# Earlier input projection and convolution for the second chunk, run in the idle scan PSUM banks

A Trainium2 kernel in raw Bass, reviewed for correctness before it was run.

## The reference

~~~python
import numpy as np
import jax
import jax.numpy as jnp
def _softmax(x, axis=-1):
    return jax.nn.softmax(x, axis=axis)
def _gelu(x):
    return jax.nn.gelu(x, approximate=True)
def _silu(x):
    return jax.nn.silu(x)
def _sigmoid(x):
    return jax.nn.sigmoid(x)
def _layernorm(x, axis=-1, eps=1e-05):
    m = jnp.mean(x, axis=axis, keepdims=True)
    v = jnp.var(x, axis=axis, keepdims=True)
    return (x - m) / jnp.sqrt(v + eps)
def _scatter_add(tgt, idx, src, axis=0):
    return tgt.at[idx].add(src)
def _segment_sum(src, seg, n):
    return jax.ops.segment_sum(src, seg, n)
kernel_name = 'mk_sandwich_d1_jaxref_r4_c40fd2'
def setup_inputs(seed: int=0):
    np.random.seed(seed)
    _w = jnp.asarray
    def _L0_attn_setup():
        import jax, jax.numpy as jnp
        import numpy as np
        D, E, N, D_DELTA, D_CONV = (512, 1024, 16, 128, 4)
        B_SZ, L = (1, 512)
        EPS = 1e-05
        def _silu(x):
            return x * jax.nn.sigmoid(x)
        key = jax.random.key(seed)
        ks = jax.random.split(key, 16)
        s = lambda k, shape, scale: jax.random.normal(k, shape, dtype=jnp.float32) * scale
        return {'resid': s(ks[0], (B_SZ, L, D), 1.0), 'norm_w': jnp.ones((D,), jnp.float32), 'W_skip': s(ks[1], (D, E), D ** (-0.5)), 'W_in': s(ks[2], (D, E), D ** (-0.5)), 'conv_w': s(ks[3], (D_CONV, 1, E), D_CONV ** (-0.5)), 'conv_b': s(ks[4], (E,), 0.02), 'W_delta_1': s(ks[5], (E, D_DELTA), E ** (-0.5)), 'W_delta_2': s(ks[6], (D_DELTA, E), D_DELTA ** (-0.5)), 'b_delta_2': s(ks[7], (E,), 0.02), 'W_B': s(ks[8], (E, N), E ** (-0.5)), 'W_C': s(ks[9], (E, N), E ** (-0.5)), 'A_log': s(ks[10], (E, N), 0.5), 'W_D': jnp.ones((E,), jnp.float32), 'W_out': s(ks[11], (E, D), E ** (-0.5))}
    _L0_attn_in = _L0_attn_setup()
    def _L0_ffn_setup():
        import jax, jax.numpy as jnp
        import numpy as np
        TOP_K = 8
        key = jax.random.key(seed)
        k1, k2, k3 = jax.random.split(key, 3)
        B, S, H, E = (4, 1024, 512, 64)
        hidden_states = jax.random.normal(k1, (B, S, H), dtype=jnp.float32)
        router_weight = jax.random.normal(k2, (E, H), dtype=jnp.float32)
        router_bias = jnp.zeros((E,), dtype=jnp.float32)
        expert_bias = jax.random.normal(k3, (E, H), dtype=jnp.float32) * 0.1
        return {'hidden_states': hidden_states, 'router_weight': router_weight, 'router_bias': router_bias, 'expert_bias': expert_bias}
    _L0_ffn_in = _L0_ffn_setup()
    _d = {'L0_attn_resid': _L0_attn_in['resid'], 'L0_attn_norm_w': _L0_attn_in['norm_w'], 'L0_attn_W_skip': _L0_attn_in['W_skip'], 'L0_attn_W_in': _L0_attn_in['W_in'], 'L0_attn_conv_w': _L0_attn_in['conv_w'], 'L0_attn_conv_b': _L0_attn_in['conv_b'], 'L0_attn_W_delta_1': _L0_attn_in['W_delta_1'], 'L0_attn_W_delta_2': _L0_attn_in['W_delta_2'], 'L0_attn_b_delta_2': _L0_attn_in['b_delta_2'], 'L0_attn_W_B': _L0_attn_in['W_B'], 'L0_attn_W_C': _L0_attn_in['W_C'], 'L0_attn_A_log': _L0_attn_in['A_log'], 'L0_attn_W_D': _L0_attn_in['W_D'], 'L0_attn_W_out': _L0_attn_in['W_out'], 'L0_ffn_router_weight': _L0_ffn_in['router_weight'], 'L0_ffn_router_bias': _L0_ffn_in['router_bias'], 'L0_ffn_expert_bias': _L0_ffn_in['expert_bias']}
    _x0 = _d['L0_attn_resid']
    _d['L0_attn_resid'] = jax.random.normal(jax.random.fold_in(jax.random.key(seed), 1), (2, 2048, 512), dtype=_x0.dtype)
    del _x0
    return _d
def reference(L0_attn_resid, L0_attn_norm_w, L0_attn_W_skip, L0_attn_W_in, L0_attn_conv_w, L0_attn_conv_b, L0_attn_W_delta_1, L0_attn_W_delta_2, L0_attn_b_delta_2, L0_attn_W_B, L0_attn_W_C, L0_attn_A_log, L0_attn_W_D, L0_attn_W_out, L0_ffn_router_weight, L0_ffn_router_bias, L0_ffn_expert_bias):
    def _L0_attn_ref(resid, norm_w, W_skip, W_in, conv_w, conv_b, W_delta_1, W_delta_2, b_delta_2, W_B, W_C, A_log, W_D, W_out):
        import jax, jax.numpy as jnp
        import numpy as np
        D, E, N, D_DELTA, D_CONV = (512, 1024, 16, 128, 4)
        B_SZ, L = (1, 512)
        EPS = 1e-05
        def _silu(x):
            return x * jax.nn.sigmoid(x)
        resid_norm = resid * jax.lax.rsqrt(jnp.mean(resid * resid, axis=-1, keepdims=True) + EPS) * norm_w
        skip = resid_norm @ W_skip
        x_in = resid_norm @ W_in
        conv = jax.lax.conv_general_dilated(x_in, conv_w, window_strides=(1,), padding=[(D_CONV - 1, 0)], dimension_numbers=('NWC', 'WIO', 'NWC'), feature_group_count=E)
        x = _silu(conv + conv_b)
        delta = jax.nn.softplus(x @ W_delta_1 @ W_delta_2 + b_delta_2)
        Bm = x @ W_B
        Cm = x @ W_C
        A = -jnp.exp(A_log)
        def step(h, inp):
            d_l, B_l, C_l, x_l = inp
            A_bar = jnp.exp(d_l[:, :, None] * A)
            h = h * A_bar + (d_l * x_l)[:, :, None] * B_l[:, None, :]
            y_l = jnp.einsum('ben,bn->be', h, C_l)
            return (h, y_l)
        h0 = jnp.zeros((resid.shape[0], E, N), x.dtype)
        xs = (jnp.swapaxes(delta, 0, 1), jnp.swapaxes(Bm, 0, 1), jnp.swapaxes(Cm, 0, 1), jnp.swapaxes(x, 0, 1))
        _, ys = jax.lax.scan(step, h0, xs)
        y = jnp.swapaxes(ys, 0, 1)
        y_apply_D = y + x * W_D
        y_skip = y_apply_D * _silu(skip)
        return resid + y_skip @ W_out
    def _L0_ffn_ref(hidden_states, router_weight, router_bias, expert_bias):
        import jax, jax.numpy as jnp
        import numpy as np
        TOP_K = 8
        B, S, H = hidden_states.shape
        flat = hidden_states.reshape(B * S, H)
        logits = jnp.einsum('th,eh->te', flat, router_weight) + router_bias
        scores = jax.nn.softmax(logits, axis=-1)
        topk_w, topk_idx = jax.lax.top_k(scores, TOP_K)
        gathered_bias = expert_bias[topk_idx]
        out = flat * jnp.sum(topk_w, axis=-1, keepdims=True) + jnp.einsum('tk,tkh->th', topk_w, gathered_bias)
        return out.reshape(B, S, H)
    x = L0_attn_resid
    x = x + _layernorm(_L0_attn_ref(_layernorm(x, axis=-1), L0_attn_norm_w, L0_attn_W_skip, L0_attn_W_in, L0_attn_conv_w, L0_attn_conv_b, L0_attn_W_delta_1, L0_attn_W_delta_2, L0_attn_b_delta_2, L0_attn_W_B, L0_attn_W_C, L0_attn_A_log, L0_attn_W_D, L0_attn_W_out), axis=-1)
    x = x + _layernorm(_L0_ffn_ref(_layernorm(x, axis=-1), L0_ffn_router_weight, L0_ffn_router_bias, L0_ffn_expert_bias), axis=-1)
    return x
_drawn_inputs = setup_inputs
def setup_inputs(seed=0):
    import zlib
    import numpy as np
    out = dict(_drawn_inputs(seed))
    spreads = {'L0_attn_norm_w': (1.0, 0.2), 'L0_attn_W_D': (1.0, 0.2), 'L0_ffn_router_bias': (0.0, 2.0)}
    factors = {'L0_attn_conv_b': 5.701, 'L0_attn_b_delta_2': 22.238}
    for name, (base, spread) in spreads.items():
        noise = np.random.default_rng([zlib.crc32(name.encode()), seed]).standard_normal(out[name].shape)
        drawn = base * np.exp(spread * noise) if base else spread * noise
        out[name] = jnp.asarray(drawn.astype(out[name].dtype))
    for name, factor in factors.items():
        out[name] = (out[name] * factor).astype(out[name].dtype)
    return out
~~~

## The kernel before

This version passed the check below.

Parts that the change does not touch are left out, as marked.

~~~python
import concourse.bass as bass
from concourse import mybir
from contextlib import ExitStack
P = 128
D = 512
E = 1024
N = 16
DELTA = 128
TAPS = 4
EXPERTS = 64
TOP = 8
BATCH, LEN = 2, 2048
EPS = 1e-5
T = 256
CHUNKS = BATCH * LEN // T
PER_BATCH = LEN // T
TB = T // P
KD = D // P
ET = E // P
HALF = ET // 2
PAIRS = ET // 2
SLOTS = 32
SPAN = 2 * T
SB = SPAN // P
QE = 2 * P
STAGES_PER_BATCH = LEN // SPAN
FIRST = -3
KEPT = 6
NORMED = 8
LBC = DELTA + 2 * N
class Signal:
    def __init__(self, nc, stack, name, job, per, unit=1):
        self.sem = stack.enter_context(nc.semaphore(name))
# ... lines 34 to 52 left out
class Chain:
    def __init__(self, nc, stack, name):
        self.sem, self.count = stack.enter_context(nc.semaphore(name)), 0
    def link(self, engine, instruction):
        self.count += 1
        instruction.then_inc(self.sem, 1)
        engine.wait_ge(self.sem, self.count)
def jobs_of(i):
    ahead = {"norm": i + 3, "prep": i + 2, "scan": i, "gate": i - 1, "mix": i - 2, "route": i - 3}
    return tuple(job for job, chunk in ahead.items() if 0 <= chunk < CHUNKS)
PLAIN_SLOTS = (0, 2, 4, 7, 10, 13, 18, 22, 25, 29)
TURNED_SLOTS = tuple(s for s in range(SLOTS) if s not in PLAIN_SLOTS)
TAPPED = (-5, 1, 6, 10)
def turned_u(s):
    return s in TURNED_SLOTS
def before(slots, s):
    return s // SLOTS * len(slots) + sum(n < s % SLOTS for n in slots)
def build(nc, resid, norm_w, w_skip, w_in, conv_w, conv_b, w_delta_1, w_delta_2, b_delta_2, w_b, w_c, a_log,
          w_d, w_out, router_w, router_b, expert_b, out):
    F32 = mybir.dt.float32
    ALU, ACT, AX = mybir.AluOpType, mybir.ActivationFunctionType, mybir.AxisListType
    x_rows = resid.rearrange("b l d -> (b l) d")
    out_rows = out.rearrange("b l d -> (b l) d")
    tiles = lambda w: w.rearrange("(k p) n -> p k n", p=P)
    w_in_tiles, w_skip_tiles = tiles(w_in), tiles(w_skip)
    bc_dram = nc.dram_tensor("bc_dram", [2, 2 * N, SPAN], F32).ap()
    delta_dram = nc.dram_tensor("delta_dram", [2, P, ET, SPAN], F32).ap()
    dx_dram = nc.dram_tensor("dx_dram", [2, P, ET, SPAN], F32).ap()
    x_dram = nc.dram_tensor("x_dram", [2, P, ET, SPAN], F32).ap()
    rnt_dram = nc.dram_tensor("rnt_dram", [NORMED, P, KD, T], F32).ap()
    y_dram = nc.dram_tensor("y_dram", [2, 2, PAIRS, P, TB, QE], F32).ap()
    jobs = [jobs_of(i) for i in range(FIRST, CHUNKS + 3)]
    sec = Section(jobs)
    due = sec.due
    with ExitStack() as stack:
        def sb(name, *shape):
            return stack.enter_context(nc.sbuf_tensor(name, list(shape), F32))
# ... lines 90 to 93 left out
        neg_a = sb("neg_a", P, ET, N)
        taps, cbias = sb("taps", P, ET, TAPS), sb("cbias", P, ET)
        bdelta, dskip, nw = sb("bdelta", P, ET), sb("dskip", P, ET), sb("nw", P, KD)
        rbias, ones = sb("rbias", 1, EXPERTS), sb("ones", 1, P)
# ... lines 98 to 101 left out
        kept = sb("kept", P, KEPT, 4, TB)
        edge, tail = sb("edge", P, ET, TAPS - 1), sb("tail", P, ET, TAPS - 1)
        hv = sb("hv", P, 2, 2, T)
        x = sb("x", P, ET, T)
# ... lines 106 to 129 left out
        bank = stack.enter_context(nc.psum_tensor("bank", [P, 2, SPAN], F32))
        y_sum = stack.enter_context(nc.psum_tensor("y_sum", [P, SB, QE], F32))
        mixed, routed = (stack.enter_context(nc.psum_tensor(n, [P, 512], F32)) for n in ("mixed", "routed"))
        pair_banks = [stack.enter_context(nc.psum_tensor(f"pair_bank{n}", [P, 512], F32)) for n in range(2)]
# ... lines 134 to 193 left out
        loads, a_ready, diag_made, ident_made, router_in, router_turned, vectors_ready, constants_made = (
            stack.enter_context(nc.semaphore(n)) for n in
# ... lines 196 to 198 left out
        router_rows = x1[0:EXPERTS, 0, :]
        vector_rows = h2[0:KD + (TAPS + 3) * ET, 0, 0:P]
        vectors = [norm_w, conv_b, b_delta_2, w_d] + [conv_w[k, 0] for k in range(TAPS)]
        small_loads, row = [(router_rows, router_w)], 0
        for v in vectors:
# ... lines 204 to 209 left out
        with nc.Block() as block:
# ... lines 211 to 229 left out
            def _(act):
# ... lines 231 to 235 left out
                for to, scale in ((nw[:], 1.0), (cbias[:], 0.5), (bdelta[:], 1.0), (dskip[:], 1.0)):
                    nc.scalar.activation(to, turned[:, at:at + to.shape[1]], ACT.Copy, scale=scale)
                    at += to.shape[1]
                nc.scalar.activation(taps[:], turned[:, at:at + TAPS * ET].rearrange("p (k e) -> p e k", k=TAPS),
                                     ACT.Copy, scale=0.5).then_inc(vectors_ready, 1)
            @block.vector
# ... lines 242 to 247 left out
                pe.wait_ge(ident_made, 2)
                for k in range(KD):
                    nc.tensor.transpose(mixed[:, k * EXPERTS:(k + 1) * EXPERTS],
                                        router_rows[:, k * P:(k + 1) * P], ident[0:EXPERTS, 0:EXPERTS])
                nc.tensor.transpose(pair_banks[0][:, 0:vector_rows.shape[0]], vector_rows,
                                    ident[0:vector_rows.shape[0], 0:vector_rows.shape[0]]).then_inc(router_turned, 1)
        nc.all_engine_barrier(sem_only=True)
        def pair_bank(p):
            return pair_banks[p % 2]
        def dx_bank(k):
            return routed if k else pair_banks[1]
        def per_block(ap):
            return ap.rearrange("(b p) d -> p b d", p=P)
        def rows(chunk):
            return per_block(x_rows[chunk * T:(chunk + 1) * T, :])
        def slot_of(t, s):
            t, s = t + s // SLOTS, s % SLOTS
            return (t, s) if 0 <= t < len(jobs) and "scan" in jobs[t] else None
        def place(t, s):
            chunk = FIRST + t
            quarter = chunk % 2 * 2 + s // N
            return chunk // 2, quarter, s % N, s // N, chunk * SLOTS + s
        def prepared(t, half):
            return (FIRST + t) // 2 * 2 + half - 2 - FIRST
        def at(step, slot):
            return [(t, slot + (step - t) * SLOTS) for t in (step - 1, step, step + 1) if 0 <= t < len(jobs)]
        with nc.Block() as block:
            @block.sync
            def _(sp):
# ... lines 277 to 345 left out
                def load_acc(t, p):
                    if not (0 <= t < len(jobs) and "mix" in jobs[t]):
                        return
                    chunk = FIRST + t - 2
                    scanned = chunk // 2 * 2 + p // 2 - FIRST
                    if v := due(sp, y_stored, scanned, p % 2 + 1):
                        sp.wait_ge(y_stored.sem, v)
# ... lines 353 to 356 left out
                def store_y(t, k):
# ... lines 358 to 362 left out
                    for p in (quarter % 2, ):
                        if v := due(sp, acc_loaded[p], 2 * stage - FIRST - 1, 2):
                            sp.wait_ge(acc_loaded[p].sem, v)
                    sp.dma_start(y_dram[stage % 2, :, quarter].rearrange("h p b e -> p h b e"),
                                 y_out[:].rearrange("p (h b) e -> p h b e", h=2)).then_inc(y_stored.sem, 16)
                for step in range(-1, len(jobs) + 1):
                    odd = (FIRST + step) % 2
                    for slot in range(SLOTS):
                        if slot == 1:
                            load_quarter(step, 1)
                        if slot == 4:
                            load_x(step, 1)
                        if slot == (26 if odd else 17):
                            load_quarter(step + 1, 0)
                        if slot == (27 if odd else 20):
                            load_x(step + 1, 0)
                        if slot == 19:
# ... lines 380 to 399 left out
                        for t, s in at(step, slot):
                            jobs_now, i = jobs[t], FIRST + t
                            side, half = (i + 2) // 2 % 2, i % 2
                            part = slice(half * T, (half + 1) * T)
# ... lines 404 to 407 left out
                            if "gate" in jobs_now and s == 25:
                                if v := due(sp, rnt_stored, t - 4, 1):
                                    sp.wait_ge(rnt_stored.sem, v)
                                if v := due(sp, skip_done, t, PAIRS):
                                    sp.wait_ge(skip_done.sem, v)
                                sp.dma_start(rnt_gate[:], rnt_dram[(i - 1) % NORMED]).then_inc(gate_rnt_loaded.sem, 16)
                            if "mix" in jobs_now and s == 20:
                                if v := due(sp, x1_ready, t, 1):
                                    sp.wait_ge(x1_ready.sem, v)
                                sp.dma_start(xp[:], rows(i - 2)).then_inc(xp_loaded.sem, 16)
                            if "prep" in jobs_now:
                                for p in range(PAIRS):
                                    if s == TAPPED[p] + 6:
                                        if v := due(sp, x_ready, t, p + 1):
                                            sp.wait_ge(x_ready.sem, v)
                                        if v := due(sp, xq_loaded, t - 1, 2):
                                            sp.wait_ge(xq_loaded.sem, v)
                                        sp.dma_start(x_dram[side, :, 2 * p:2 * p + 2, part], x[:, 2 * p:2 * p + 2]).then_inc(
                                            x_stored[p % 2].sem, 16)
                                if s == 20:
                                    if v := due(sp, bc_ready, t, 1):
                                        sp.wait_ge(bc_ready.sem, v)
# ... lines 430 to 598 left out
            def _(act):
                def scaled(to, of, scale, bias):
                    return nc.scalar.activation(to, of, ACT.Identity, bias=bias, scale=scale)
                def decay(t, s, q):
# ... lines 603 to 606 left out
                    if v := due(act, delta_loaded[k], t, 1):
                        act.wait_ge(delta_loaded[k].sem, v)
                    if turned_u(s):
                        if v := due(act, scan_done, t, 2 * (s - 2)):
                            act.wait_ge(scan_done.sem, v)
                        to = operand[:, number % 3, q]
                    else:
                        if v := due(act, scan_done, t, 2 * (s - 1) + q + 1):
                            act.wait_ge(scan_done.sem, v)
                        to = bank[:, q]
                    et = 2 * quarter + q
                    nc.scalar.activation(to, delta_q[:, k, q], ACT.Exp,
                                         scale=neg_a[:, et, n:n + 1]).then_inc(exp_ready.sem, 1)
                def make_ut(t, s, pair):
                    if not (now := slot_of(t, s)):
                        return
                    t, s = now
                    stage, _, n, k, _ = place(t, s)
                    if not turned_u(s):
                        return
                    j = before(TURNED_SLOTS, s)
                    if v := due(act, dxt_ready, t, 2 * k + pair + 1):
                        act.wait_ge(dxt_ready.sem, v)
                    if v := due(act, lbc_ready, prepared(t, pair), 1):
                        act.wait_ge(lbc_ready.sem, v)
                    if v := due(act, ut_turned, t, 2 * j - 2):
                        act.wait_ge(ut_turned.sem, v)
                    for b in (2 * pair, 2 * pair + 1):
                        last = nc.scalar.activation(u_t[:, j % 2, b], dx_t[:, k, b], ACT.Copy,
                                                    scale=lbc[:, stage % 2, b, DELTA + n:DELTA + n + 1])
                    if pair:
                        last.then_inc(ut_ready.sem, 1)
                def take_dxt(t, k, pair):
                    if not slot_of(t, 0):
                        return
                    if v := due(act, dxt_turned, t, 2 * k + pair + 1):
                        act.wait_ge(dxt_turned.sem, v)
                    nc.scalar.activation(dx_t[:, k, 2 * pair:2 * pair + 2].rearrange("p b e -> p (b e)"), dx_bank(k)[:],
                                         ACT.Copy).then_inc(dxt_ready.sem, 1)
                def take_y(t, k):
# ... lines 647 to 650 left out
                    if v := due(act, y_stored, t, k):
                        act.wait_ge(y_stored.sem, v)
                    for pair in range(2):
                        part = slice(2 * pair, 2 * pair + 2)
                        nc.scalar.activation(y_out[:, part], y_sum[:, part], ACT.Copy,
                                             scale=0.5).then_inc(y_read.sem, 1)
# ... lines 657 to 659 left out
                for step in range(-1, len(jobs) + 1):
                    for slot in range(SLOTS):
# ... lines 662 to 669 left out
                        for t, s in at(step, slot):
                            jobs_now, i = jobs[t], FIRST + t
                            if "norm" in jobs_now:
                                if s == 6:
# ... lines 674 to 684 left out
                                    if v := due(act, rnt_stored, t - 1, 1):
                                        act.wait_ge(rnt_stored.sem, v)
                                    for j in range(2):
                                        last = nc.scalar.activation(rnt[:, k + j, :],
                                                                    mixed[:, j * T:(j + 1) * T],
                                                                    ACT.Copy, scale=nw[:, k + j:k + j + 1])
                                    last.then_inc(rnt_ready.sem, 1)
                            if "prep" in jobs_now:
                                for p in range(PAIRS):
                                    if s == TAPPED[p] + 4:
                                        if v := due(act, conv_done, t, 2 * p + 2):
                                            act.wait_ge(conv_done.sem, v)
                                        if v := due(act, x_ready, t, p - 1):
                                            act.wait_ge(x_ready.sem, v)
                                        if v := due(act, tail_ready, t, p + 1):
                                            act.wait_ge(tail_ready.sem, v)
                                        nc.scalar.activation(pair_bank(p)[:],
                                                             hv[:, p % 2].rearrange("p e t -> p (e t)"),
                                                             ACT.Tanh).then_inc(th_ready.sem, 1)
                                for p in range(PAIRS):
                                    if s == TAPPED[p]:
                                        if v := due(act, in_done, t, 2 * p + 2):
                                            act.wait_ge(in_done.sem, v)
                                        if v := due(act, x_ready, t, p - 1):
                                            act.wait_ge(x_ready.sem, v)
                                        for e in range(2):
                                            et = 2 * p + e
                                            last = scaled(hv[:, p % 2, e, TAPS - 1:],
                                                          pair_bank(p)[:, e * T + TAPS - 1:(e + 1) * T],
                                                          taps[:, et, TAPS - 1:TAPS], cbias[:, et:et + 1])
                                        last.then_inc(xin_ready.sem, 1)
                                    if s == (21, 21, 24, 24)[p]:
                                        if v := due(act, z_done, t, p + 1):
                                            act.wait_ge(z_done.sem, v)
                                        if v := due(act, delta_stored[p // 2], t - 1, 1):
                                            act.wait_ge(delta_stored[p // 2].sem, v)
                                        for e in range(2):
                                            et = 2 * p + e
                                            last = nc.scalar.activation(delta[:, et, :], pair_bank(p)[:, e * T:(e + 1) * T],
                                                                        ACT.Softplus, bias=bdelta[:, et:et + 1])
                                        last.then_inc(delta_ready.sem, 1)
# ... lines 726 to 732 left out
                                if s == 19:
                                    if v := due(act, lbc_turned, t, 1):
                                        act.wait_ge(lbc_turned.sem, v)
                                    if v := due(act, z_done, t - 1, PAIRS):
                                        act.wait_ge(z_done.sem, v)
                                    if v := due(act, eb_done, t - 1, TB):
# ... lines 739 to 744 left out
                            if "mix" in jobs_now:
                                for p in range(PAIRS):
                                    if s == 3 * p + 16:
                                        if v := due(act, skip_done, t, p + 1):
# ... lines 749 to 819 left out
            def _(dve):
# ... lines 821 to 831 left out
                def scan(t, s):
# ... lines 833 to 840 left out
                    for q in range(2):
                        et = 2 * quarter + q
                        if v := due(dve, exp_ready, t, 2 * s + q + 1):
                            dve.wait_ge(exp_ready.sem, v)
                        first, second = bank[:, q], operand[:, number % 3, q]
                        if turned_u(s):
                            if v := due(dve, ut_turned, t, 2 * before(TURNED_SLOTS, s) + q + 1):
                                dve.wait_ge(ut_turned.sem, v)
                            first, second = second, first
                        start = 0.0 if stage % STAGES_PER_BATCH == 0 else carry[:, n // 2, carry_place(number - 2 * SLOTS), et:et + 1]
                        nc.vector.tensor_tensor_scan(h[:, number % 3, q], first, second, start, ALU.mult,
                                                     ALU.add).then_inc(scan_done.sem, 1)
                def carry_place(number):
                    return number % 2 ^ (number // 2 * 2 % 3 == 2)
                def save_carries(t, s):
# ... lines 856 to 861 left out
                    first = number % 3
                    both = h[:, 0:3:2] if first == 2 else h[:, first:first + 2]
                    copied(carry[:, n // 2, :, 2 * quarter:2 * quarter + 2],
                           both[:, :, :, SPAN - 1]).then_inc(carry_saved.sem, 1)
                for step in range(-1, len(jobs) + 1):
                    for slot in range(SLOTS):
# ... lines 868 to 871 left out
                        for t, s in at(step, slot):
                            jobs_now, i = jobs[t], FIRST + t
                            if "norm" in jobs_now and s == -8:
                                if v := due(dve, x_loaded, t, 1):
                                    dve.wait_ge(x_loaded.sem, v)
                                if v := due(dve, s_ready, t - 1, 1):
                                    dve.wait_ge(s_ready.sem, v)
                                moments(xn, mvx, var_x)
                            if "prep" in jobs_now:
                                for p in range(PAIRS):
                                    if s == TAPPED[p] + 4:
                                        if v := due(dve, th_ready, t, p + 1):
                                            dve.wait_ge(th_ready.sem, v)
                                        if v := due(dve, dx_ready, t - 1, 2):
                                            dve.wait_ge(dx_ready.sem, v)
                                        if v := due(dve, lbc_done, t - 1, 1):
                                            dve.wait_ge(lbc_done.sem, v)
                                        for stored in x_stored:
                                            if v := due(dve, stored, t - 1, 2):
                                                dve.wait_ge(stored.sem, v)
                                        nc.vector.scalar_tensor_tensor(
                                            out=x[:, 2 * p:2 * p + 2, :].rearrange("p e t -> p (e t)"),
                                            in0=pair_bank(p)[:], scalar=1.0,
                                            in1=hv[:, p % 2].rearrange("p e t -> p (e t)"), op0=ALU.add,
                                            op1=ALU.mult).then_inc(x_ready.sem, 1)
                                for p in range(PAIRS):
                                    if s in (TAPPED[p], TAPPED[p] + 2):
                                        e = (s - TAPPED[p]) // 2
                                        et = 2 * p + e
                                        row, halo = hv[:, p % 2, e], edge[:, et]
                                        got = pair_bank(p)[:, e * T:(e + 1) * T]
                                        if v := due(dve, xin_ready, t, p + 1):
                                            dve.wait_ge(xin_ready.sem, v)
                                        if v := due(dve, edge_ready, t - 1, 1):
                                            dve.wait_ge(edge_ready.sem, v)
                                        def weighed(to, of, k, onto):
                                            return nc.vector.scalar_tensor_tensor(
                                                out=to, in0=of, scalar=taps[:, et, k:k + 1], in1=onto, op0=ALU.mult,
                                                op1=ALU.add)
                                        width = TAPS - 1
                                        if (i + 2) % PER_BATCH == 0:
                                            halo = cbias[:, et:et + 1].to_broadcast([P, width])
                                        link(weighed(row[:, 0:width], got[:, 0:width], width, halo))
                                        if e:
                                            pair = pair_bank(p).rearrange("p (e t) -> p e t", e=2)
                                            copied(tail[:, 2 * p:2 * p + 2], pair[:, :, T - width:]).then_inc(
                                                tail_ready.sem, 1)
                                        for k in range(TAPS - 1):
                                            reach = TAPS - 1 - k
                                            last = weighed(row[:, reach:], got[:, 0:T - reach], k, row[:, reach:])
                                            if k < TAPS - 2:
                                                link(last)
                                        last.then_inc(conv_done.sem, 1)
                            if "mix" in jobs_now:
                                for p in range(PAIRS):
                                    if s == 3 * p + 16:
                                        if v := due(dve, thg_ready, t, p + 1):
# ... lines 929 to 1007 left out
            def _(pe):
# ... lines 1009 to 1024 left out
                def add_turned(to, of, start, stop):
                    return matmul(to, lhsT=of, rhs=ident[:], is_transpose=True, start=start, stop=stop,
                                  skip_group_check=True)
                def add_y(t, s, pair):
                    if not (now := slot_of(t, s)):
                        return
# ... lines 1031 to 1052 left out
                    if pair:
                        last.then_inc(hc_read.sem, 1)
                def turn_dx(t, k, pair):
                    if not slot_of(t, 0):
                        return
                    if v := due(pe, dx_loaded[k], t, 1):
                        pe.wait_ge(dx_loaded[k].sem, v)
                    if v := due(pe, dxt_ready, t, 2 * k + pair):
                        pe.wait_ge(dxt_ready.sem, v)
                    if k:
                        for read, step in ((gate_ready, t - 1), (o_ready, t - 1)):
                            if v := due(pe, read, step, read.per):
                                pe.wait_ge(read.sem, v)
                    else:
                        if v := due(pe, delta_ready, t - 1, PAIRS):
                            pe.wait_ge(delta_ready.sem, v)
                    for b in range(2):
                        for q in range(2):
                            last = transpose(dx_bank(k)[:, (2 * b + q) * P:(2 * b + q + 1) * P],
                                             dx_q[:, k, q, (2 * pair + b) * P:(2 * pair + b + 1) * P], ident[:])
                    last.then_inc(dxt_turned.sem, 1)
                def side_work(step, slot, late):
                    if (slot, late) in ((28, 0), (29, 1)):
                        turn_dx(step + 1, 0, late)
                    if late and slot in (9, 11):
                        turn_dx(step, 1, slot // 11)
                    for t, s in at(step, slot):
                        jobs_now, i = jobs[t], FIRST + t
                        if "route" in jobs_now:
                            if s in (26, 28) and late:
                                b = (s - 26) // 2
                                if v := due(pe, h2_ready, t, b + 1):
                                    pe.wait_ge(h2_ready.sem, v)
                                if v := due(pe, gate_ready, t, PAIRS):
                                    pe.wait_ge(gate_ready.sem, v)
                                if b and (v := due(pe, h2t_ready, t, b)):
# ... lines 1089 to 1092 left out
                                last.then_inc(h2_turned.sem, 1)
                            if s == 31 and late:
                                if v := due(pe, h2t_ready, t, TB):
                                    pe.wait_ge(h2t_ready.sem, v)
# ... lines 1097 to 1102 left out
                                last.then_inc(logits_done.sem, 1)
                            if s == 35 and late:
                                if v := due(pe, w_ready, t, 1):
                                    pe.wait_ge(w_ready.sem, v)
                                for b in range(TB):
                                    last = transpose(routed[0:EXPERTS, b * P:(b + 1) * P], rem[:, b], ident[:])
                                last.then_inc(w_turned.sem, 1)
                            if s in (37, 39) and late:
                                b = (s - 37) // 2
                                if v := due(pe, wt_ready, t, 1):
# ... lines 1113 to 1115 left out
                                matmul(routed[:], wt[:, b], ebias[:], start=True,
                                       stop=True).then_inc(eb_done.sem, 1)
                        if "norm" in jobs_now and s in (11, 13) and late:
                            k0 = s - 11
                            if v := due(pe, rn_ready, t, TB):
# ... lines 1121 to 1123 left out
                            if v := due(pe, rnt_ready, t, k0 // 2):
                                pe.wait_ge(rnt_ready.sem, v)
                            for k in range(2):
                                for b in range(TB):
                                    last = transpose(mixed[:, k * T + b * P:k * T + (b + 1) * P],
                                                     xn[:, b, (k0 + k) * P:(k0 + k + 1) * P], ident[:])
                            last.then_inc(rn_turned.sem, 1)
                        if "prep" in jobs_now:
                            for p in range(PAIRS):
                                if (s, late) in ((TAPPED[p] - 3, 1), (TAPPED[p] - 2, 0)):
                                    e = s - TAPPED[p] + 3
                                    if not p and (v := due(pe, delta_ready, t - 1, PAIRS)):
                                        pe.wait_ge(delta_ready.sem, v)
                                    if v := due(pe, rnt_ready, t - 1, 2):
                                        pe.wait_ge(rnt_ready.sem, v)
                                    if v := due(pe, win_loaded[p % 2], t, p // 2 + 1):
                                        pe.wait_ge(win_loaded[p % 2].sem, v)
                                    if v := due(pe, x_ready, t, p - 1):
                                        pe.wait_ge(x_ready.sem, v)
                                    if p == 1 and (v := due(pe, dxt_ready, t, 2)):
                                        pe.wait_ge(dxt_ready.sem, v)
                                    for k in range(KD):
                                        last = matmul(pair_bank(p)[:, e * T:(e + 1) * T],
                                                      win[:, p % 2, k, e * P:(e + 1) * P],
                                                      rnt[:, k, :], start=(k == 0), stop=(k == KD - 1))
                                    last.then_inc(in_done.sem, 1)
                                if s == (11, 12, 13, 15)[p] and not late:
                                    if v := due(pe, x_ready, t, max(p + 1, 3)):
                                        pe.wait_ge(x_ready.sem, v)
                                    if t == -2 - FIRST and p == 0:
                                        pe.wait_ge(loads, 16 * len(large_loads))
                                    for et in (2 * p, 2 * p + 1):
                                        for b in range(TB):
                                            last = matmul(pair_banks[0][:, b * LBC:(b + 1) * LBC],
                                                          x[:, et, b * P:(b + 1) * P], wlbc[:, et, :],
                                                          start=(et == 0 and b == 0), stop=(et == ET - 1),
                                                          skip_group_check=True)
                                    if p == PAIRS - 1:
                                        last.then_inc(lbc_done.sem, 1)
                                if p == 0 and s == 17 and not late:
                                    if v := due(pe, lbc_ready, t, 1):
                                        pe.wait_ge(lbc_ready.sem, v)
# ... lines 1166 to 1171 left out
                                    last.then_inc(lbc_turned.sem, 1)
                                if (s, late) == ((19, 0), (19, 1), (22, 0), (22, 1))[p]:
                                    if v := due(pe, low_ready, t, 1):
                                        pe.wait_ge(low_ready.sem, v)
# ... lines 1176 to 1179 left out
                                    for e in range(2):
                                        et = 2 * p + e
                                        last = matmul(pair_bank(p)[:, e * T:(e + 1) * T],
                                                      wd2[:, et * P:(et + 1) * P], low[:], start=True, stop=True)
                                    last.then_inc(z_done.sem, 1)
                        if "mix" in jobs_now:
                            for p in range(PAIRS):
                                if (s, late) in ((3 * p + 13, 1), (3 * p + 14, 0)):
                                    e = s - 3 * p - 13
                                    if v := due(pe, gate_rnt_loaded, t - 1, 1):
# ... lines 1190 to 1202 left out
                                    if e:
                                        last.then_inc(skip_done.sem, 1)
                                if s == 3 * p + 15 and late:
                                    if not p and (v := due(pe, rnt_ready, t, 2)):
                                        pe.wait_ge(rnt_ready.sem, v)
# ... lines 1208 to 1218 left out
                            b = int(s >= 32)
                            et = 2 * (s - 26) + late if not b else s - 32
                            if 26 <= s < 30 or (32 <= s < 32 + ET and late):
                                if v := due(pe, ys_ready, t, PAIRS):
# ... lines 1223 to 1243 left out
_INS = ['L0_attn_resid', 'L0_attn_norm_w', 'L0_attn_W_skip', 'L0_attn_W_in', 'L0_attn_conv_w', 'L0_attn_conv_b',
        'L0_attn_W_delta_1', 'L0_attn_W_delta_2', 'L0_attn_b_delta_2', 'L0_attn_W_B', 'L0_attn_W_C', 'L0_attn_A_log',
        'L0_attn_W_D', 'L0_attn_W_out', 'L0_ffn_router_weight', 'L0_ffn_router_bias', 'L0_ffn_expert_bias']
def kernel(**inputs):
# ... lines 1248 to 1253 left out
    for name in _INS:
        a = _np.ascontiguousarray(inputs[name])
        arrays[f"in_{name}"] = a
        args.append(nc.dram_tensor(f"in_{name}", a.shape, _mybir.dt.from_np(a.dtype), kind="ExternalInput").ap())
    shape = arrays["in_L0_attn_resid"].shape
    args.append(nc.dram_tensor("out_0", shape, _mybir.dt.float32, kind="ExternalOutput").ap())
# ... lines 1260 to 1263 left out
~~~

## The change

Before the first scan starts, the two PSUM banks of `bank` are idle. The change uses them for the input projection, convolution and tanh of the second chunk, in place of the shared `pair_banks`. That lets this chunk's preparation start seven to eight slots earlier for its first three pairs and six slots earlier for its last (`TAPPED_SECOND` against `TAPPED`), overlapping the delta and B/C work of the first chunk and shortening the pipeline's start. A wait on `x_ready` in `decay` hands the banks back to the scan, and every other chunk keeps its schedule.

~~~diff
--- before.py
+++ after.py
@@ -62,10 +62,14 @@
     return tuple(job for job, chunk in ahead.items() if 0 <= chunk < CHUNKS)
 PLAIN_SLOTS = (0, 2, 4, 7, 10, 13, 18, 22, 25, 29)
 TURNED_SLOTS = tuple(s for s in range(SLOTS) if s not in PLAIN_SLOTS)
 TAPPED = (-5, 1, 6, 10)
+TAPPED_SECOND = (-12, -7, -2, 4)
+SECOND = -1 - FIRST
 def turned_u(s):
     return s in TURNED_SLOTS
+def tapped(t, p):
+    return (TAPPED_SECOND if t == SECOND else TAPPED)[p]
 def before(slots, s):
     return s // SLOTS * len(slots) + sum(n < s % SLOTS for n in slots)
 def build(nc, resid, norm_w, w_skip, w_in, conv_w, conv_b, w_delta_1, w_delta_2, b_delta_2, w_b, w_c, a_log,
           w_d, w_out, router_w, router_b, expert_b, out):
@@ -253,8 +257,10 @@
                                     ident[0:vector_rows.shape[0], 0:vector_rows.shape[0]]).then_inc(router_turned, 1)
         nc.all_engine_barrier(sem_only=True)
         def pair_bank(p):
             return pair_banks[p % 2]
+        def in_bank(t, p):
+            return bank[:, p % 2] if t == SECOND else pair_bank(p)
         def dx_bank(k):
             return routed if k else pair_banks[1]
         def per_block(ap):
             return ap.rearrange("(b p) d -> p b d", p=P)
@@ -416,9 +422,9 @@
                                     sp.wait_ge(x1_ready.sem, v)
                                 sp.dma_start(xp[:], rows(i - 2)).then_inc(xp_loaded.sem, 16)
                             if "prep" in jobs_now:
                                 for p in range(PAIRS):
-                                    if s == TAPPED[p] + 6:
+                                    if s == tapped(t, p) + 6:
                                         if v := due(sp, x_ready, t, p + 1):
                                             sp.wait_ge(x_ready.sem, v)
                                         if v := due(sp, xq_loaded, t - 1, 2):
                                             sp.wait_ge(xq_loaded.sem, v)
@@ -612,8 +618,10 @@
                         to = operand[:, number % 3, q]
                     else:
                         if v := due(act, scan_done, t, 2 * (s - 1) + q + 1):
                             act.wait_ge(scan_done.sem, v)
+                        if v := due(act, x_ready, SECOND, PAIRS):
+                            act.wait_ge(x_ready.sem, v)
                         to = bank[:, q]
                     et = 2 * quarter + q
                     nc.scalar.activation(to, delta_q[:, k, q], ACT.Exp,
                                          scale=neg_a[:, et, n:n + 1]).then_inc(exp_ready.sem, 1)
@@ -690,28 +698,28 @@
                                                                     ACT.Copy, scale=nw[:, k + j:k + j + 1])
                                     last.then_inc(rnt_ready.sem, 1)
                             if "prep" in jobs_now:
                                 for p in range(PAIRS):
-                                    if s == TAPPED[p] + 4:
+                                    if s == tapped(t, p) + 4:
                                         if v := due(act, conv_done, t, 2 * p + 2):
                                             act.wait_ge(conv_done.sem, v)
                                         if v := due(act, x_ready, t, p - 1):
                                             act.wait_ge(x_ready.sem, v)
                                         if v := due(act, tail_ready, t, p + 1):
                                             act.wait_ge(tail_ready.sem, v)
-                                        nc.scalar.activation(pair_bank(p)[:],
+                                        nc.scalar.activation(in_bank(t, p)[:],
                                                              hv[:, p % 2].rearrange("p e t -> p (e t)"),
                                                              ACT.Tanh).then_inc(th_ready.sem, 1)
                                 for p in range(PAIRS):
-                                    if s == TAPPED[p]:
+                                    if s == tapped(t, p):
                                         if v := due(act, in_done, t, 2 * p + 2):
                                             act.wait_ge(in_done.sem, v)
                                         if v := due(act, x_ready, t, p - 1):
                                             act.wait_ge(x_ready.sem, v)
                                         for e in range(2):
                                             et = 2 * p + e
                                             last = scaled(hv[:, p % 2, e, TAPS - 1:],
-                                                          pair_bank(p)[:, e * T + TAPS - 1:(e + 1) * T],
+                                                          in_bank(t, p)[:, e * T + TAPS - 1:(e + 1) * T],
                                                           taps[:, et, TAPS - 1:TAPS], cbias[:, et:et + 1])
                                         last.then_inc(xin_ready.sem, 1)
                                     if s == (21, 21, 24, 24)[p]:
                                         if v := due(act, z_done, t, p + 1):
@@ -878,9 +886,9 @@
                                     dve.wait_ge(s_ready.sem, v)
                                 moments(xn, mvx, var_x)
                             if "prep" in jobs_now:
                                 for p in range(PAIRS):
-                                    if s == TAPPED[p] + 4:
+                                    if s == tapped(t, p) + 4:
                                         if v := due(dve, th_ready, t, p + 1):
                                             dve.wait_ge(th_ready.sem, v)
                                         if v := due(dve, dx_ready, t - 1, 2):
                                             dve.wait_ge(dx_ready.sem, v)
@@ -890,17 +898,17 @@
                                             if v := due(dve, stored, t - 1, 2):
                                                 dve.wait_ge(stored.sem, v)
                                         nc.vector.scalar_tensor_tensor(
                                             out=x[:, 2 * p:2 * p + 2, :].rearrange("p e t -> p (e t)"),
-                                            in0=pair_bank(p)[:], scalar=1.0,
+                                            in0=in_bank(t, p)[:], scalar=1.0,
                                             in1=hv[:, p % 2].rearrange("p e t -> p (e t)"), op0=ALU.add,
                                             op1=ALU.mult).then_inc(x_ready.sem, 1)
                                 for p in range(PAIRS):
-                                    if s in (TAPPED[p], TAPPED[p] + 2):
-                                        e = (s - TAPPED[p]) // 2
+                                    if s in (tapped(t, p), tapped(t, p) + 2):
+                                        e = (s - tapped(t, p)) // 2
                                         et = 2 * p + e
                                         row, halo = hv[:, p % 2, e], edge[:, et]
-                                        got = pair_bank(p)[:, e * T:(e + 1) * T]
+                                        got = in_bank(t, p)[:, e * T:(e + 1) * T]
                                         if v := due(dve, xin_ready, t, p + 1):
                                             dve.wait_ge(xin_ready.sem, v)
                                         if v := due(dve, edge_ready, t - 1, 1):
                                             dve.wait_ge(edge_ready.sem, v)
@@ -912,9 +920,9 @@
                                         if (i + 2) % PER_BATCH == 0:
                                             halo = cbias[:, et:et + 1].to_broadcast([P, width])
                                         link(weighed(row[:, 0:width], got[:, 0:width], width, halo))
                                         if e:
-                                            pair = pair_bank(p).rearrange("p (e t) -> p e t", e=2)
+                                            pair = in_bank(t, p).rearrange("p (e t) -> p e t", e=2)
                                             copied(tail[:, 2 * p:2 * p + 2], pair[:, :, T - width:]).then_inc(
                                                 tail_ready.sem, 1)
                                         for k in range(TAPS - 1):
                                             reach = TAPS - 1 - k
@@ -1129,10 +1137,10 @@
                                                      xn[:, b, (k0 + k) * P:(k0 + k + 1) * P], ident[:])
                             last.then_inc(rn_turned.sem, 1)
                         if "prep" in jobs_now:
                             for p in range(PAIRS):
-                                if (s, late) in ((TAPPED[p] - 3, 1), (TAPPED[p] - 2, 0)):
-                                    e = s - TAPPED[p] + 3
+                                if (s, late) in ((tapped(t, p) - 3, 1), (tapped(t, p) - 2, 0)):
+                                    e = s - tapped(t, p) + 3
                                     if not p and (v := due(pe, delta_ready, t - 1, PAIRS)):
                                         pe.wait_ge(delta_ready.sem, v)
                                     if v := due(pe, rnt_ready, t - 1, 2):
                                         pe.wait_ge(rnt_ready.sem, v)
@@ -1142,9 +1150,9 @@
                                         pe.wait_ge(x_ready.sem, v)
                                     if p == 1 and (v := due(pe, dxt_ready, t, 2)):
                                         pe.wait_ge(dxt_ready.sem, v)
                                     for k in range(KD):
-                                        last = matmul(pair_bank(p)[:, e * T:(e + 1) * T],
+                                        last = matmul(in_bank(t, p)[:, e * T:(e + 1) * T],
                                                       win[:, p % 2, k, e * P:(e + 1) * P],
                                                       rnt[:, k, :], start=(k == 0), stop=(k == KD - 1))
                                     last.then_inc(in_done.sem, 1)
                                 if s == (11, 12, 13, 15)[p] and not late:
~~~

## The check

The check is the build for the chip, then a run in the instruction-level simulator with its race detector on. The run must end, and the outputs must be finite and agree with the reference within bounds. The ways it can end:

A. it passes
B. a data race: two accesses to the same memory (SBUF, PSUM or DRAM) that nothing orders, a PSUM bank conflict among them
C. a semaphore race: a wait that different increments can meet, or an increment or clear that is not ordered with a wait and can change what the wait sees
D. deadlock or hang: instructions wait on each other for ever, whether the build finds the cycle, the simulator stops, or the run times out
E. NaN or inf turns up in an output or on the way
F. wrong values: finite, but they differ from the reference by more than the check allows
G. a read of memory that was never written or still holds another tile's data, or an access out of bounds
H. the build refuses the kernel: no space, an operand or instruction that the hardware rules do not allow, or a check of the builder such as low-precision accumulation
I. the chip stops the program with an error

## The review, before the run

**Which trip changes.** `SECOND = -1 - FIRST` is 2, so i = -1 and the chunk prepared is 1. The first prep is t=1 (i = -2, chunk 0), as `t == -2 - FIRST` confirms. By `at`, t=2 with negative s runs in step 1 at slot s+32.

**PE order around the new slots (least trusted).**
- The projection of pair 0 runs at `(tapped(t, p) - 3, 1)`, which is s = -15: step 1, slot 17, late.
- Its first wait is unchanged: `if not p and (v := due(pe, delta_ready, t - 1, PAIRS)): pe.wait_ge(delta_ready.sem, v)`. With t=2 it asks for all four `delta_ready` increments of t=1.
- No prep precedes t=1, so the value is 4 and the semaphore starts at 0. No earlier visible PE wait covers it: `turn_dx` returns early until a scan exists.
- `delta_ready` is raised by ACT at s = 21, 21, 24, 24 of step 1, each after `due(act, z_done, t, p + 1)`.
- `z_done` of t=1 is raised by PE at `((19, 0), (19, 1), (22, 0), (22, 1))[p]`, in step 1 slots 19 and 22.
- PE is in order, so slot 17 late precedes slot 19. PE waits for deltas that need four z groups standing behind that wait in its own stream. ACT then stops on `z_done`.
- Under the old table the projection was at s = -8, step 1 slot 24 late, after the last z at slot 22. The wait was satisfiable there.
- The wait protects `pair_banks`, which hold z until Softplus reads it. With `in_bank` returning `bank` for t=2 it is not needed at this point, but it is still emitted. Nothing visible breaks the cycle.

**bank.**
- Within t=2, pairs 0/2 and 1/3 share a bank. The matmul waits `due(pe, x_ready, t, p - 1)`, so pair 2 follows pair 0's last read and pair 3 follows pair 1's.
- The first scan is t=3. Slot 0 is plain, so ACT writes `bank[:, q]` there after the new `due(act, x_ready, SECOND, PAIRS)`.
- The PE write of turned slot 1 must already follow the slot 0 scan that reads the bank, so it inherits that order. Its exact wait is in omitted lines.
- The last t=2 reader is at s = 8 of step 2, before ACT reaches t=3, so this wait closes no cycle.

**pair_banks.** The t=2 lbc matmuls at slot 11 write `pair_banks[0]` after the t=1 delta reads. The `delta_ready` wait is what orders that, so dropping it outright would require it to move to the lbc site.

**hv, x, tail.**
- `hv` writes wait `x_ready, t, p - 1`; for p=0 this is three of the previous trip.
- `x` writes wait for `dx_ready`, `lbc_done` and both `x_stored` of t=1.
- The waits for these producers of the `x` write of pair 0 now stand at step 1 slot 24. The visible producers (lbc at 15, x stores up to 16) stand at earlier slots. The producers of `dx_ready` and `edge_ready` are in omitted lines.

**rnt.** The norm transposes of t=1 are at slots 11 and 13, before slot 17. The last t=1 projection reads `rnt` at slot 8. The order is preserved.

**win.** The load slots are omitted and unchanged. The projection waits `win_loaded`, so a late load cannot race, though it could add another stall.

**Semaphore counts.** All five engines use `tapped(t, p)`, so increments per trip are unchanged. `in_done` of t=1 ends at slot 8 before t=2 starts at 17. `x_ready` of t=1 ends at 14 before t=2 starts at 24.

**Shapes and numerics.** `bank[:, p % 2]` is [P, 512] fp32, one full bank, the same shape as a pair bank. Slices and the rearrange fit. PSUM allocation stays at eight banks. The arithmetic is the same, and each projection's first matmul starts its own group.

Chances: A 4%, B 2%, C 1%, D 90%, E 0.5%, F 1%, G 0.5%, H 1%, I 0%.

Forecast: D

## The result

The version deadlocked.

~~~text
DeadlockException: Deadlock detected!
simulate(): machine quiescent with 17 timeline(s) still parked — deadlock:
  core 0 I-10813: parked on SemWait { wait: SyncWait { sync_type: semaphore, id: 133, ant_name: Some("xin_ready"), wait_mode: sem_ge_imm, wait_value: Some(5), wait_reg: None }, receive_overhead_ns: 11 }
  core 0 I-162: parked on SemWait { wait: SyncWait { sync_type: semaphore, id: 146, ant_name: Some("delta_ready"), wait_mode: sem_ge_imm, wait_value: Some(2), wait_reg: None }, receive_overhead_ns: 0 }
  core 0 I-17437: parked on SemWait { wait: SyncWait { sync_type: semaphore, id: 146, ant_name: Some("delta_ready"), wait_mode: sem_ge_imm, wait_value: Some(4), wait_reg: None }, receive_overhead_ns: 12 }
  core 0 I-2354: parked on SemWait { wait: SyncWait { sync_type: semaphore, id: 146, ant_name: Some("delta_ready"), wait_mode: sem_ge_imm, wait_value: Some(2), wait_reg: None }, receive_overhead_ns: 35 }
  core 0 I-2356: parked on DeviceAcquire { device: Engine { engine: Pool, component: WAIT_STAGE }, role: OTHER, parts: DeviceParts { mask: 65535, mode: 0 } }
  core 0 I-2358: parked on DeviceAcquire { device: Engine { engine: Pool, component: WAIT_STAGE }, role: OTHER, parts: DeviceParts { mask: 65535, mode: 0 } }
  core 0 I-2360: parked on DeviceAcquire { device: Engine { engine: Pool, component: WAIT_STAGE }, role: OTHER, parts: DeviceParts { mask: 65535, mode: 0 } }
  core 0 I-2362: parked on DeviceAcquire { device: Engine { engine: Pool, component: WAIT_STAGE }, role: OTHER, parts: DeviceParts { mask: 65535, mode: 0 } }
  core 0 I-2364: parked on DeviceAcquire { device: Engine { engine: Pool, component: WAIT_STAGE }, role: OTHER, parts: DeviceParts { mask: 65535, mode: 0 } }
  core 0 I-2366: parked on DeviceAcquire { device: Engine { engine: Pool, component: WAIT_STAGE }, role: OTHER, parts: DeviceParts { mask: 65535, mode: 0 } }
  core 0 I-2368: parked on DeviceAcquire { device: Engine { engine: Pool, component: WAIT_STAGE }, role: OTHER, parts: DeviceParts { mask: 65535, mode: 0 } }
  core 0 I-2370: parked on DeviceAcquire { device: Engine { engine: Pool, component: WAIT_STAGE }, role: OTHER, parts: DeviceParts { mask: 65535, mode: 0 } }
  core 0 I-2377: parked on DeviceAcquire { device: Engine { engine: Pool, component: ISSUE_QUEUE }, role: OTHER, parts: DeviceParts { mask: 65535, mode: 0 } }
  core 0 I-5755: parked on SemWait { wait: SyncWait { sync_type: semaphore, id: 132, ant_name: Some("in_done"), wait_mode: sem_ge_imm, wait_value: Some(10), wait_reg: None }, r
~~~

## The repair

A later version passed the same check. Against the failing version:

~~~diff
--- before.py
+++ after.py
@@ -1134,19 +1134,19 @@
                             for k in range(2):
                                 for b in range(TB):
                                     last = transpose(mixed[:, k * T + b * P:k * T + (b + 1) * P],
                                                      xn[:, b, (k0 + k) * P:(k0 + k + 1) * P], ident[:])
                             last.then_inc(rn_turned.sem, 1)
                         if "prep" in jobs_now:
                             for p in range(PAIRS):
                                 if (s, late) in ((tapped(t, p) - 3, 1), (tapped(t, p) - 2, 0)):
                                     e = s - tapped(t, p) + 3
-                                    if not p and (v := due(pe, delta_ready, t - 1, PAIRS)):
+                                    if not p and t != SECOND and (v := due(pe, delta_ready, t - 1, PAIRS)):
                                         pe.wait_ge(delta_ready.sem, v)
                                     if v := due(pe, rnt_ready, t - 1, 2):
                                         pe.wait_ge(rnt_ready.sem, v)
                                     if v := due(pe, win_loaded[p % 2], t, p // 2 + 1):
                                         pe.wait_ge(win_loaded[p % 2].sem, v)
                                     if v := due(pe, x_ready, t, p - 1):
                                         pe.wait_ge(x_ready.sem, v)
                                     if p == 1 and (v := due(pe, dxt_ready, t, 2)):
                                         pe.wait_ge(dxt_ready.sem, v)
~~~

## Why

**The lines.** The change moved the second chunk's projection earlier through `tapped(t, p)`, but left this wait in front of its first pair: `if not p and (v := due(pe, delta_ready, t - 1, PAIRS)): pe.wait_ge(delta_ready.sem, v)`.

**Code order in step 1.** `SECOND` is 2, and `tapped(2, 0)` is -12. For t=2, s is the step 1 slot minus 32.

- PE, slot 17 late (s = -15): the wait above, for the four `delta_ready` increments of t=1. Pair 0's matmuls follow there and in slot 18.
- PE, slots 19 and 22: the delta matmuls of t=1, which raise `z_done`.
- ACT, slot 20 (s = -12): `if v := due(act, in_done, t, 2 * p + 2):` for t=2, p=0.
- ACT, slots 21 and 24: `if s == (21, 21, 24, 24)[p]:`, the Softplus of t=1, which raises `delta_ready`.

**Who waits for whom.** PE stands at slot 17 until `delta_ready` reaches 4. Those increments come from ACT at slots 21 and 24, and two links stop them, each enough alone. ACT stands at slot 20 for `in_done` from matmuls behind PE's wait. Softplus also needs `z_done` from PE's slots 19 and 22, behind the same wait.

**The values.** Prep at t=1 is the first.
- It raises `in_done` twice for each of four pairs, so ACT waits for 8 + 2 = 10: the tool shows `in_done` with `Some(10)`.
- It raises `xin_ready` four times, so DVE waits for 5: `xin_ready` with `Some(5)`.
- PE's value is 4: `delta_ready` with `Some(4)`. The other visible PE wait on four deltas, in `turn_dx` with k=0, returns until t=3, where by the same count it asks for 8.

Two more timelines want `delta_ready` at 2. Their code is in omitted lines; the Pool entries, whose ids follow I-2354, appear to queue behind that one. They are consequences.

With the old table the wait stood at s = -8, slot 24 late. That was after the last z matmul, and ACT's `in_done` wait was at slot 27, after all the Softplus work.

**The repair.** The one changed line adds `t != SECOND`, so PE no longer takes the wait at t=2. Both links then open: PE runs the projection and then the z matmuls, and ACT passes slot 20 and reaches Softplus.

It cures the fault. The wait kept PE from overwriting z in `pair_banks` before Softplus read it. At t=2 the projection writes `bank`, so it cannot overwrite that z.

The next visible write to `pair_banks[0]` is the lbc matmul at s = 11 of t=2. It waits on `x_ready` for three pairs, hence on the third tanh of t=2, which ACT issues after every Softplus of t=1. The version passed with the race detector on. All other trips keep the wait.

The new `x_ready` wait in `decay` and the changed uses of `in_bank` are not part of the fault. The repair leaves them, and the earlier slots, as they are.

**Not settled.** `Section.due` is in omitted lines, though the three printed values fit the reading above. The engine of I-17437 is inferred from its value and from the order of the blocks. The tool's list is cut before its end.

## On a chip

The same streams would hang a chip: PE waits for a semaphore that ACT can raise only after PE instructions placed behind that wait. This rests on the code and on the Trainium skill page "Debugging Trainium Hangs", which lists an unsatisfiable set of semaphore waits as a cause of hangs; it was not run on a chip.

## The review in hindsight

The review was right. The deciding step was placing the untouched `delta_ready` wait at "step 1, slot 17, late" and the `z_done` producers at "slots 19 and 22" of the same PE stream. It also noted that the old position, slot 24, was satisfiable.

One slip had no bearing on the forecast: "All five engines use `tapped(t, p)`" is a miscount, since the diff uses it in four streams, SP, ACT, DVE and PE. Two statements on ordering were flawed. "ACT then stops on `z_done`" misses that ACT reaches `if s == tapped(t, p):` at slot 20, one slot before the first Softplus, and parks on `in_done` there. The tool shows that wait. It is a second link of the cycle, and mapping `tapped(2, 0)` = -12 onto ACT's stream would have shown it.

The review also said that "dropping it outright would require it to move to the lbc site". The repair drops the wait for t=2 without moving it, and passes. The lbc site already has `due(pe, x_ready, t, max(p + 1, 3))`. For t=2 that follows tanh work which ACT issues after all of t=1's Softplus. Following that wait back through DVE and ACT would have closed the point.

## What to carry to other kernels

When work is moved earlier in a hand-synchronised schedule, list every wait that moves with it. For each, place all the producers it counts, and what those producers wait for, in each engine's code order; none may stand behind the moved wait.

When a stage is also given a different buffer, ask of each old wait which buffer it protected. A guard for the buffer no longer written may be droppable for those trips. Check first that the later writers of that buffer are ordered by other waits, that the guard ordered nothing else, and that the new buffer has its own guards.
